# Rescheduling the shared expert around the routed-expert loop: group 3 moved into the early phase, two PSUM banks for the activation transpose, new weighing turns

A Trainium2 kernel in raw Bass, reviewed for correctness before it was run.

## The reference

~~~python
import numpy as np
import jax
import jax.numpy as jnp
def _softmax(x, axis=-1):
    return jax.nn.softmax(x, axis=axis)
def _gelu(x):
    return jax.nn.gelu(x, approximate=True)
def _silu(x):
    return jax.nn.silu(x)
def _sigmoid(x):
    return jax.nn.sigmoid(x)
def _layernorm(x, axis=-1, eps=1e-05):
    m = jnp.mean(x, axis=axis, keepdims=True)
    v = jnp.var(x, axis=axis, keepdims=True)
    return (x - m) / jnp.sqrt(v + eps)
def _scatter_add(tgt, idx, src, axis=0):
    return tgt.at[idx].add(src)
def _segment_sum(src, seg, n):
    return jax.ops.segment_sum(src, seg, n)
kernel_name = 'mk_xattn_ffn_d1_seqx_r8_1b0d84'
def setup_inputs(seed: int=0):
    np.random.seed(seed)
    _w = jnp.asarray
    def _rec_inputs():
        import jax
        import jax.numpy as jnp
        _rk = jax.random.key(seed)
        x = -0.0005207 + 1.001 * jax.random.normal(jax.random.fold_in(_rk, 1), (64, 64, 256), jnp.float32)
        _lenS = 64 - jax.random.randint(jax.random.fold_in(_rk, 7), (64,), 0, max(1, 64 // 4) + 1, jnp.int32)
        _lenS2 = 64 - jax.random.randint(jax.random.fold_in(_rk, 8), (64,), 0, max(1, 64 // 4) + 1, jnp.int32)
        _ctx_2048P = jax.random.normal(jax.random.fold_in(_rk, 12), (64, 16, 256), jnp.float32)
        _ctx_2048c = jax.random.dirichlet(jax.random.fold_in(_rk, 512), 0.3 * jnp.ones((16,), jnp.float32), (64, 64))
        _ctx_2048t = jnp.einsum('bsk,bkd->bsd', _ctx_2048c, _ctx_2048P)
        _ctx_2048t = _ctx_2048t * jax.lax.rsqrt(jnp.mean(jnp.square(_ctx_2048t)) + 1e-12) * 0.953939
        ctx_2048 = -5.72187e-05 + 0.999849 * (_ctx_2048t + 0.3 * jax.random.normal(jax.random.fold_in(_rk, 612), (64, 64, 256), jnp.float32))
        _validS = jnp.arange(64)[None, :] < _lenS[:, None]
        _validS2 = jnp.arange(64)[None, :] < _lenS2[:, None]
        _causal = jnp.tril(jnp.ones((64, 64), dtype=bool))
        mask_BxSx4224_bf0 = jnp.logical_not(jnp.ones((64, 64, 528), dtype=bool))
        return (x, ctx_2048, mask_BxSx4224_bf0)
    x, ctx_2048, mask_BxSx4224_bf0 = _rec_inputs()
    def _L0_xattn_setup():
        import jax, jax.numpy as jnp
        import numpy as np
        import math
        DIM = 256
        B, Q_LEN, KV_LEN = (8, 128, 512)
        key = jax.random.key(seed)
        ks = jax.random.split(key, 8)
        x = jax.random.normal(ks[0], (B, Q_LEN, DIM), dtype=jnp.float32)
        mask = jnp.zeros((B, Q_LEN, KV_LEN + Q_LEN), dtype=bool)
        k_cache = jax.random.normal(ks[1], (B, KV_LEN, DIM), dtype=jnp.float32)
        v_cache = jax.random.normal(ks[2], (B, KV_LEN, DIM), dtype=jnp.float32)
        scale = 1.0 / math.sqrt(DIM)
        wq = jax.random.normal(ks[3], (DIM, DIM), dtype=jnp.float32) * scale
        wk = jax.random.normal(ks[4], (DIM, DIM), dtype=jnp.float32) * scale
        wv = jax.random.normal(ks[5], (DIM, DIM), dtype=jnp.float32) * scale
        wo = jax.random.normal(ks[6], (DIM, DIM), dtype=jnp.float32) * scale
        return {'x': x, 'mask': mask, 'k_cache': k_cache, 'v_cache': v_cache, 'wq': wq, 'wk': wk, 'wv': wv, 'wo': wo}
    _L0_xattn_all = _L0_xattn_setup()
    _L0_xattn_in = {k: v for k, v in _L0_xattn_all.items() if k in ('wq', 'wk', 'wv', 'wo')}
    del _L0_xattn_all
    def _L0_ffn_setup():
        import jax, jax.numpy as jnp
        import numpy as np
        B, S, H = (1, 128, 256)
        E, F, FS = (32, 96, 512)
        TOP_K = 4
        SCALE = 0.02
        key = jax.random.key(seed)
        ks = jax.random.split(key, 9)
        return {'hidden_states': jax.random.normal(ks[0], (B, S, H), jnp.float32), 'router_weight': jax.random.normal(ks[1], (E, H), jnp.float32) * SCALE, 'w_gate': jax.random.normal(ks[2], (E, H, F), jnp.float32) * SCALE, 'w_up': jax.random.normal(ks[3], (E, H, F), jnp.float32) * SCALE, 'w_down': jax.random.normal(ks[4], (E, F, H), jnp.float32) * SCALE, 'sw_gate': jax.random.normal(ks[5], (H, FS), jnp.float32) * SCALE, 'sw_up': jax.random.normal(ks[6], (H, FS), jnp.float32) * SCALE, 'sw_down': jax.random.normal(ks[7], (FS, H), jnp.float32) * SCALE, 'sgate_w': jax.random.normal(ks[8], (H, 1), jnp.float32) * SCALE}
    _L0_ffn_all = _L0_ffn_setup()
    _L0_ffn_in = {k: v for k, v in _L0_ffn_all.items() if k in ('router_weight', 'w_gate', 'w_up', 'w_down', 'sw_gate', 'sw_up', 'sw_down', 'sgate_w')}
    del _L0_ffn_all
    return {'x': x, 'ctx_2048': ctx_2048, 'mask_BxSx4224_bf0': mask_BxSx4224_bf0, 'L0_xattn_wq': _L0_xattn_in['wq'], 'L0_xattn_wk': _L0_xattn_in['wk'], 'L0_xattn_wv': _L0_xattn_in['wv'], 'L0_xattn_wo': _L0_xattn_in['wo'], 'L0_ffn_router_weight': _L0_ffn_in['router_weight'], 'L0_ffn_w_gate': _L0_ffn_in['w_gate'], 'L0_ffn_w_up': _L0_ffn_in['w_up'], 'L0_ffn_w_down': _L0_ffn_in['w_down'], 'L0_ffn_sw_gate': _L0_ffn_in['sw_gate'], 'L0_ffn_sw_up': _L0_ffn_in['sw_up'], 'L0_ffn_sw_down': _L0_ffn_in['sw_down'], 'L0_ffn_sgate_w': _L0_ffn_in['sgate_w']}
def reference(x, ctx_2048, mask_BxSx4224_bf0, L0_xattn_wq, L0_xattn_wk, L0_xattn_wv, L0_xattn_wo, L0_ffn_router_weight, L0_ffn_w_gate, L0_ffn_w_up, L0_ffn_w_down, L0_ffn_sw_gate, L0_ffn_sw_up, L0_ffn_sw_down, L0_ffn_sgate_w):
    import jax
    import jax.numpy as jnp
    def _L0_xattn_ref(x, mask, k_cache, v_cache, wq, wk, wv, wo):
        import jax, jax.numpy as jnp
        import numpy as np
        import math
        DIM = 256
        B, Q_LEN, KV_LEN = (8, 128, 512)
        q = jnp.einsum('bsd,ed->bse', x, wq)
        k_new = jnp.einsum('bsd,ed->bse', x, wk)
        v_new = jnp.einsum('bsd,ed->bse', x, wv)
        k = jnp.concatenate([k_cache, k_new], axis=1)
        v = jnp.concatenate([v_cache, v_new], axis=1)
        scale = 1.0 / math.sqrt(q.shape[-1])
        scores = jnp.einsum('bqd,bkd->bqk', q, k) * scale
        attn = jax.nn.softmax(scores, axis=-1)
        out = jnp.einsum('bqk,bkd->bqd', attn, v)
        return jnp.einsum('bqd,ed->bqe', out, wo)
    def _L0_ffn_ref(hidden_states, router_weight, w_gate, w_up, w_down, sw_gate, sw_up, sw_down, sgate_w):
        import jax, jax.numpy as jnp
        import numpy as np
        B, S, H = (1, 128, 256)
        E, F, FS = (32, 96, 512)
        TOP_K = 4
        SCALE = 0.02
        b, s, h = hidden_states.shape
        x = hidden_states.reshape(-1, h)
        T = x.shape[0]
        logits = x @ router_weight.T
        probs = jax.nn.softmax(logits.astype(jnp.float32), axis=-1)
        topv, topi = jax.lax.top_k(probs, TOP_K)
        topv = topv / jnp.sum(topv, axis=-1, keepdims=True)
        topv = topv.astype(probs.dtype)
        combine = jnp.zeros((T, E), probs.dtype).at[jnp.arange(T)[:, None], topi].add(topv)
        g = jnp.einsum('th,ehf->etf', x, w_gate)
        u = jnp.einsum('th,ehf->etf', x, w_up)
        act = jax.nn.silu(g) * u
        out = jnp.einsum('te,etf,efh->th', combine, act, w_down)
        shared = jax.nn.silu(x @ sw_gate) * (x @ sw_up) @ sw_down
        out = out + jax.nn.sigmoid(x @ sgate_w) * shared
        return out.reshape(b, s, h)
    x = x + _L0_xattn_ref(_layernorm(x, axis=-1), mask_BxSx4224_bf0, ctx_2048, ctx_2048, L0_xattn_wq, L0_xattn_wk, L0_xattn_wv, L0_xattn_wo)
    x = x + _L0_ffn_ref(_layernorm(x, axis=-1), L0_ffn_router_weight, L0_ffn_w_gate, L0_ffn_w_up, L0_ffn_w_down, L0_ffn_sw_gate, L0_ffn_sw_up, L0_ffn_sw_down, L0_ffn_sgate_w)
    return x
_drawn_inputs = setup_inputs
def setup_inputs(seed=0):
    import zlib
    import numpy as np
    out = dict(_drawn_inputs(seed))
    spreads = {}
    factors = {'L0_ffn_router_weight': 8.0,
     'L0_ffn_w_gate': 8.0,
     'L0_ffn_w_up': 8.0,
     'L0_ffn_w_down': 8.0,
     'L0_ffn_sw_gate': 4.911,
     'L0_ffn_sw_up': 4.829,
     'L0_ffn_sw_down': 4.861,
     'L0_ffn_sgate_w': 8.0}
    for name, (base, spread) in spreads.items():
        noise = np.random.default_rng([zlib.crc32(name.encode()), seed]).standard_normal(out[name].shape)
        drawn = base * np.exp(spread * noise) if base else spread * noise
        out[name] = jnp.asarray(drawn.astype(out[name].dtype))
    for name, factor in factors.items():
        out[name] = (out[name] * factor).astype(out[name].dtype)
    return out
~~~

## The kernel before

This version passed the check below.

Parts that the change does not touch are left out, as marked.

~~~python
from contextlib import ExitStack
import numpy as np
import concourse.bass as bass
from concourse import mybir
ALU = mybir.AluOpType
ACT = mybir.ActivationFunctionType
AXIS = mybir.AxisListType
F32 = mybir.dt.float32
F32R = mybir.dt.float32r
BF16 = mybir.dt.bfloat16
F16 = mybir.dt.float16
I32 = mybir.dt.int32
U32 = mybir.dt.uint32
P = 128
D = 256
DC = D // P
SEQ = 64
EXPERTS = 32
TOP = 4
F = 96
FS = 512
QUARTER = 32
EPS = 1e-5
SCALE = 1.0 / 16.0
ROW = D + 2 * TOP
RING = 6
BLOCK_SCATTERS = 2 * TOP
def build_xattn_moe(nc, x, ctx, ctx_t, wq_t, wk_t, wv_t, wo_t, router_t, w_gate_up, w_down,
                    sw_gate_up, sw_down, sent, returned, out):
    tokens = x.shape[0]
    tiles = tokens // P
    blocks = tiles // 2
    slot_tiles = (tokens * TOP + QUARTER * EXPERTS) // P
    whole_tiles = (tokens * TOP - (P - QUARTER) * EXPERTS) // P
    mixed_tiles = slot_tiles - whole_tiles
    columns = whole_tiles + 4 * mixed_tiles
    pairs = slot_tiles // 2
    groups = tokens // 512
    GT = 4
    FB = FS // P
    EARLY = 3
    SENT_A_STEP = 7
    HEADS = 4
    DOWNS = 4
    YR = 4
    FIRST_MIXED = 3
    LEAD = 2 * FIRST_MIXED
    assert blocks >= RING and pairs % 4 == 0 and tokens * TOP == tiles * P * TOP
    assert whole_tiles == LEAD + 3 * mixed_tiles + 2 and EARLY * 512 >= 4 * 2 * DC * F
    x_v = x.rearrange("(t p) d -> p t d", p=P)
    ctx_v = ctx.rearrange("(q k) d -> k q d", k=SEQ)
    ctx_t_v = ctx_t.rearrange("(c p) t -> p c t", p=P)
    out_v = out.rearrange("(t p) d -> p t d", p=P)
    sent_head = sent[0:EXPERTS * tokens].rearrange("(e r) w -> r e w", r=tokens)[0:P]
    returned_v = returned[P * slot_tiles:P * slot_tiles + tokens * TOP].rearrange("(t p k) d -> p t k d", p=P, k=TOP)
    with ExitStack() as stack:
        def sb(name, shape, dt=F32):
            return stack.enter_context(nc.sbuf_tensor(name, shape, dt))
        def sem(name):
            return stack.enter_context(nc.semaphore(name))
        def under(*parts):
            with ExitStack() as passing:
                return [passing.enter_context(nc.sbuf_tensor(name, [P, words], dt))
                        for name, words, dt in parts]
        def by_chunk(which, n=0):
            return which[:, n * DC * D:(n + 1) * DC * D].rearrange("p (c e) -> p c e", c=DC)
        def by_tile(which, n=0):
            return which[:, n * 2 * D:(n + 1) * 2 * D].rearrange("p (j d) -> p j d", j=2)
        resid = sb("resid", [P, tiles, D])
        hnt = sb("hnt", [P, DC, tokens])
        w_gu = sb("w_gu", [P, DC, EXPERTS, 2 * F])
# ... lines 72 to 156 left out
        ones_e = sb("ones_e", [EXPERTS, P])
        region = sb("region", [EXPERTS, 1])
        lane = sb("lane", [EXPERTS, 1])
        lanes_after = sb("lanes_after", [P, 1])
        lanes_mixed = sb("lanes_mixed", [P, 1])
        slot_no = sb("slot_no", [P, slot_tiles])
        count_ci = sb("count_ci", [EXPERTS, 1], I32)
        padded_ci = sb("padded_ci", [EXPERTS, 2], I32)
        padded_c = sb("padded_c", [EXPERTS, 2])
        last_c = sb("last_c", [EXPERTS, 2])
        ends_c = sb("ends_c", [EXPERTS, 2])
        starts_c = sb("starts_c", [EXPERTS, 2])
        shift_c = sb("shift_c", [EXPERTS, 2])
        meant = sb("meant", [P, 4, TOP])
        meant_no = sb("meant_no", [P, 4, TOP])
        back_to = sb("back_to", [P, 4])
        back = sb("back", [P, slot_tiles], I32)
        psum = [stack.enter_context(nc.psum_tensor(f"bank{i}", [P, 512], F32)) for i in range(8)]
        b_t, b_q, b_k, b_v, b_s, b_p, b_o, b_y = psum
        scores = b_s[:, 0:256].rearrange("p (j s k) -> p j s k", j=2, s=2)
        logit_view = b_p[:, 256:256 + 2 * (EXPERTS + 1)].rearrange("p (j e) -> p j e", j=2)
        pos_bank = b_p[:, 324:324 + 2 * EXPERTS]
        pos_view = pos_bank.rearrange("p (j e) -> p j e", j=2)
        count_view = b_p[0:EXPERTS, 400:401]
        ends_view = b_p[0:EXPERTS, 404:406]
        total_view = b_p[0:EXPERTS, 408:409]
        from_view, new_view = b_p[:, 0:columns], b_p[:, columns:2 * columns]
        gt_banks = (b_t, b_p)
        gu_views = [bank[:, 0:4 * F].rearrange("p (s f) -> p s f", s=2) for bank in (b_q, b_o)]
        down_banks = (b_k, b_y)
        gate_banks, up_banks, sum_banks = (b_q, b_s), (b_v, b_k), (b_y, b_o)
        S = {n: sem(n) for n in (
            "consts", "dve_consts", "no_rows", "shared_w", "expert_w", "down_w",
            "x_stats", "x_moments", "x_var", "rstd_ready", "xn_ready", "xnt_psum", "xnt_ready", "xnt_lo_ready",
            "w_hi_ready", "w_lo_ready",
            "q_psum", "qt_ready", "k_psum", "kt_ready", "v_psum", "v_ready",
            "scores_psum", "negmax_ready", "probs_ready", "probst_psum", "probst_ready",
            "o_psum", "o_ready", "ot_psum", "ot_ready", "ot_lo_ready", "y_psum", "rinv_ready", "attended",
            "h_stats_s", "h_moments_s", "h_var_s", "hn_ready", "hnt_psum", "hnt_ready",
            "logits_psum", "logits_ready", "numbered", "named_ready", "breath", "top_val_ready", "top_idx_ready",
            "onehot_ready", "chosen_ready", "taken_ready", "pos_psum", "pos_read", "slot_ready",
            "count_psum", "ends_psum", "table_psum", "route_dve", "route_act", "tables_ready",
            "gt_psum", "gt_ready", "gu_psum", "gate_e_ready", "act_e_ready",
            "act_et_psum", "act_et_ready", "down_psum", "down_ready",
            "gu_copied", "rounded", "dn_copied_act", "dn_copied_dve",
            "meant_ready", "meant_no_ready", "back_to_ready", "back_ready",
            "sg_psum", "su_psum", "silu_ready", "shared_act", "shared_psum", "unit_psum", "shared_added",
            "pick_step", "out_done")}
        w_in = [sem(f"{w}_in") for w in ("wq", "wk", "wv", "wo", "router")]
        x_in = [sem(f"x_in{u}") for u in range(2)]
        ctx_in = [sem(f"ctx_in{u}") for u in range(2)]
        ctxt_in = [sem(f"ctxt_in{u}") for u in range(2)]
        rows_sent = [sem(f"rows_sent{u}") for u in range(RING)]
        tile_in = [sem(f"tile_in{u}") for u in range(RING)]
        down_sent = [sem(f"down_sent{u}") for u in range(DOWNS)]
        picked_in = [sem(f"picked_in{u}") for u in range(YR)]
        AMID, BEHIND = EARLY, EARLY + 1
        POOL_CONSTS = 17
        IDENT_MADE = 5
        WARMING = 24
        WARMING_ON = 3
        DVE_CONSTS = 2
        MARK = {"diffs": 1, "padded": 8, "from": 31, "gate_den": 35}
        def wait(eng, name, count):
            if count > 0:
                eng.wait_ge(S[name], count)
        def there(b):
            return 0 <= b < blocks
        def tile_of(t):
            return resid[:, t, :]
        def unit_after(pair):
            k = (pair - 4) // 5
            return k if (pair - 4) % 5 == 0 and 0 <= k < 2 * FB + GT else None
        def mixed(pair):
            return (pair - FIRST_MIXED) % 2 == 0 and 0 <= (pair - FIRST_MIXED) // 2 < mixed_tiles
        def mixed_until(pair):
            return min(max((pair - FIRST_MIXED) // 2 + 1, 0), mixed_tiles)
        def column_of(pair):
            return 2 * pair + 3 * mixed_until(pair - 1)
        def tile_loads(pair):
            return sum(5 if mixed(p) else 2 for p in range(pair % RING, pair + 1, RING))
        def quarter(q):
            return slice(QUARTER * q, QUARTER * q + QUARTER)
        def sums_until(g):
            return g - (1 if g > AMID else 0)
        TURNS = ((0, 1, 0, 3), (1, 1, 0, 3), (1, 1, 0, 2), (1, 1, 1, 0))
        assert len(TURNS) == groups - BEHIND and sum(map(sum, TURNS)) == tiles // 2
        def weighed_by(g, f):
            done = sum(map(sum, TURNS[:max(g - BEHIND, 0)]))
            return done + (sum(TURNS[g - BEHIND][:f + 1]) if g >= BEHIND else 0)
        block = stack.enter_context(nc.Block())
        @block.sync
        def _(sp):
            def load_x(b):
                u, n = b % 2, b // 2
                if n > 0:
                    sp.wait_ge(x_in[u], 16 * n)
                sp.dma_start(resid[:, 2 * b:2 * b + 2, :], x_v[:, 2 * b:2 * b + 2, :]) \
                    .then_inc(x_in[u], 16)
            def load_ctx_t(b):
                wait(sp, "scores_psum", b - 1)
                sp.dma_start(ctxt_sb[b % 2], ctx_t_v[:, :, 256 * b:256 * b + 256]) \
                    .then_inc(ctxt_in[b % 2], 16)
            def load_ctx(b):
                wait(sp, "o_psum", b - 1)
                sp.dma_start(values[b % 2][0:SEQ, :, :], ctx_v[:, 4 * b:4 * b + 4, :]).then_inc(ctx_in[b % 2], 16)
            def load_experts(n):
                e = EXPERTS // blocks
                sp.dma_start(w_gu[:, :, e * n:e * n + e, :], w_gate_up[:, :, e * n:e * n + e, :]) \
                    .then_inc(S["expert_w"], 16)
            load_x(0)
            for n in range(-2, blocks):
                if there(n + 3):
                    load_x(n + 3)
                if there(n + 2):
                    load_ctx_t(n + 2)
# ... lines 273 to 294 left out
            for pair in range(pairs):
                u = pair % RING
                first, size = column_of(pair), QUARTER if mixed(pair) else P
                _, at = nc.values_load_multi_w_load_instructions(
                    tile_row[0:1, first:first + (5 if mixed(pair) else 2)], engines=[mybir.EngineType.SP],
                    min_val=0, max_val=EXPERTS * tokens - size,
                    skip_runtime_bounds_check_because="a tile's first row is a row of an expert's "
# ... lines 302 to 315 left out
            sp.wait_ge(S["pick_step"], TOP * tiles)
            for t in range(tiles - GT, tiles):
                sp.wait_ge(S["shared_added"], t + 1)
                sp.dma_start(out_v[:, t, :], tile_of(t)).then_inc(S["out_done"], 16)
            sp.wait_ge(S["out_done"], 16 * (groups - 1 + GT))
        @block.gpsimd
        def _(pool):
# ... lines 323 to 353 left out
            def inverse_roots(n):
                first, last = (0 if there(n + 2) else 2), (4 if there(n - 3) else 2)
                if first < last:
                    wait(pool, "x_var", min(n + 3, blocks))
# ... lines 358 to 366 left out
            def send():
# ... lines 368 to 375 left out
                pool.indirect_dma_start(
                    out=sent,
                    out_offset=bass.IndirectOffsetOnAxis(ap=slot[:, 2 * b + j, k:k + 1], axis=0),
                    in_=rows[:, u, j, :], in_offset=None).then_inc(rows_sent[u], 16)
            def breathe(times):
                for _ in range(times):
# ... lines 382 to 384 left out
            def may_send(n):
                return sent_now[0] < len(sends) and sends[sent_now[0]][0] <= n
            for n in range(-2, blocks + 5):
                for turn in range(SENT_A_STEP):
                    if may_send(n - 7 if turn < 4 else n - 6):
                        send()
                        if n > blocks:
# ... lines 392 to 398 left out
            for pair in range(pairs):
# ... lines 400 to 402 left out
                for s in range(2):
# ... lines 404 to 406 left out
                    pool.indirect_dma_start(
                        out=returned,
                        out_offset=bass.IndirectOffsetOnAxis(ap=back[:, t:t + 1], axis=0),
                        in_=down_e[u][:, s, :], in_offset=None).then_inc(down_sent[u], 16)
        @block.scalar
        def _(act):
# ... lines 413 to 526 left out
            def copy_gate_up(pair):
                if pair == FIRST_MIXED:
                    act.wait_ge(S["su_psum"], FB * EARLY)
                    act.wait_ge(S["expert_w"], 16 * blocks)
                wait(act, "gu_psum", pair - 1 if pair > FIRST_MIXED else 0)
                for q in range(4):
                    last = act.copy(gu_copy[:, q, :, :],
# ... lines 534 to 536 left out
            def copy_down(pair):
                if pair == FIRST_MIXED:
                    act.wait_ge(S["down_w"], 16)
                wait(act, "down_psum", pair - 1 if pair > FIRST_MIXED else 0)
                for q in (2, 3):
                    last = act.copy(dn_copy[:, q, :], w_dn[:, bass.ds(copied_e[pair][q], 1), :]
# ... lines 543 to 547 left out
            for pair in range(pairs):
# ... lines 549 to 558 left out
                if k is not None and k < 2 * FB and k % 2 == 0:
                    wait(act, "sg_psum", FB * AMID + k // 2 + 1)
                    act.activation(act_t[:, k // 2, :], b_s[:, :], ACT.Silu).then_inc(S["silu_ready"], 1)
            def store(g):
                act.wait_ge(S["pick_step"], TOP * GT * (g + 1))
                act.wait_ge(S["shared_added"], GT * (g + 1))
                act.dma_start(out_v[:, GT * g:GT * (g + 1), :], resid[:, GT * g:GT * (g + 1), :]) \
                    .then_inc(S["out_done"], 16)
# ... lines 567 to 578 left out
        def _(pe):
# ... lines 580 to 585 left out
            pe.wait_ge(S["dve_consts"], DVE_CONSTS)
            def three_products(out_view, column, stationary, moving, late_sem=None, count=0):
                terms = [(0, 0), (0, 1), (1, 0)] if column else [(0, 0), (1, 0), (0, 1)]
                for n, (s_part, m_part) in enumerate(terms):
# ... lines 590 to 611 left out
            def last_down(g):
                wait(pe, "shared_added", GT * g)
                for f in range(FB):
                    wait(pe, "shared_act", FB * g + f + 1)
# ... lines 616 to 622 left out
            def shared_down(g):
                wait(pe, "shared_added", GT * g)
                for f in range(FB):
                    wait(pe, "shared_act", FB * g + f + 1)
# ... lines 627 to 643 left out
            for n in range(-1, blocks + 5):
# ... lines 645 to 676 left out
                if there(n):
# ... lines 678 to 680 left out
                    for j in range(2):
                        last = three_products(
                            b_v[:, 256 * j:256 * j + 256], True,
                            lambda part, c: (xnt_hi, xnt_lo)[part][:, c, P * j:P * j + P],
                            lambda part, c: (w_hi[2], w_lo[2])[part][:, c, :])
                    last.then_inc(S["v_psum"], 1)
                if 0 <= n - blocks < FB:
                    wait(pe, "v_ready", blocks)
                    wait(pe, "shared_act", n - blocks)
                    shared_products(0, n - blocks, b_v, FS, "su_psum")
                if there(n - 4):
                    b = n - 4
# ... lines 693 to 780 left out
            pe.matmul(count_view, taken[blocks % 2][:, 0, :], ones_h[:, 0:1], start=True, stop=True) \
                .then_inc(S["count_psum"], 1)
            for g in range(1, EARLY):
                for f in range(FB):
                    shared_gate_up(g, f)
                    if g == 1 and f == 0:
                        pe.wait_ge(S["route_dve"], MARK["padded"])
                        pe.matmul(ends_view, upto[:, :], padded_c[:, :], start=True, stop=True)
                        pe.matmul(total_view, ones_e[:, 0:EXPERTS], padded_c[:, 0:1],
                                  start=True, stop=True).then_inc(S["ends_psum"], 1)
                    if g == 1 and f == 1:
                        pe.wait_ge(S["route_dve"], MARK["from"])
                        pe.matmul(from_view, ones_e[:, :], tile_from, start=True, stop=True)
# ... lines 794 to 809 left out
                    last.then_inc(S["gt_psum"], 1)
            def experts_of(pair):
                first = column_of(pair) + (4 if mixed(pair) else 0)
                _, values = nc.values_load_multi_w_load_instructions(
                    tile_expert[0:1, first:first + (1 if mixed(pair) else 2)], engines=[mybir.EngineType.PE],
                    min_val=0, max_val=EXPERTS - 1,
                    skip_runtime_bounds_check_because="a tile's first row over the rows of a region "
                                                      "is the number of an expert")
                return values
            def expert_up(pair, e):
                wait(pe, "gt_ready", pair + 1)
                wait(pe, "act_e_ready", pair - 1)
                view, rows_t = gu_views[pair % 2], gt[pair % 2]
                for s in (1, 0):
                    if s == 0 and mixed(pair):
                        wait(pe, "gu_copied", mixed_until(pair))
                    for c in range(DC):
                        if s == 0 and mixed(pair):
                            for q in range(4):
                                last = pe.matmul(view[quarter(q), 0, :], rows_t[:, 0, c, quarter(q)],
                                                 gu_copy[:, q, c, :], start=(c == 0), stop=(c == DC - 1),
                                                 tile_position=(0, QUARTER * q))
                        else:
                            last = pe.matmul(view[:, s, :], rows_t[:, s, c, :],
                                             w_gu[:, c, bass.ds(e[s - 2 + len(e)], 1), :]
                                             .rearrange("p e f -> p (e f)"),
                                             start=(c == 0), stop=(c == DC - 1))
                last.then_inc(S["gu_psum"], 1)
            def expert_act_transpose(pair):
                wait(pe, "act_e_ready", pair + 1)
                wait(pe, "act_et_ready", pair)
                for s in range(2):
                    last = pe.transpose(b_v[0:F, P * s:P * s + P].bitcast(F32R),
                                        act_e_r[pair % 2][:, s, :], ident_r[:, :])
                last.then_inc(S["act_et_psum"], 1)
            def expert_down(pair, e):
                wait(pe, "down_ready", pair - 1)
                wait(pe, "act_et_ready", pair + 1)
                bank, act = down_banks[pair % 2], act_et[pair % 3]
                if mixed(pair):
                    wait(pe, "dn_copied_act", mixed_until(pair))
                    wait(pe, "dn_copied_dve", mixed_until(pair))
                for s in range(2):
                    if s == 0 and mixed(pair):
                        for q in range(4):
                            pe.matmul(bank[quarter(q), 0:D], act[:, 0, quarter(q)], dn_copy[:, q, :],
                                      start=True, stop=True, tile_position=(0, QUARTER * q))
                    else:
                        last = pe.matmul(bank[:, D * s:D * s + D], act[:, s, :],
                                         w_dn[:, bass.ds(e[s - 2 + len(e)], 1), :].rearrange("p e d -> p (e d)"),
                                         start=True, stop=True)
                last.then_inc(S["down_psum"], 1)
            def shared_unit(k):
                g, f, t = AMID, k // 2, k - 2 * FB
                if t >= 0:
                    wait(pe, "shared_act", FB * g + FB)
                    wait(pe, "shared_added", GT * g + t)
                    for f in range(FB):
                        last = pe.matmul(b_s[:, 0:256], act_t[:, f, P * t:P * t + P], ws_d[:, f, :],
                                         start=(f == 0), stop=(f == FB - 1))
                    last.then_inc(S["unit_psum"], 1)
                elif k % 2 == 0:
                    wait(pe, "shared_psum", g)
                    wait(pe, "silu_ready", FB * g + f)
                    wait(pe, "shared_act", FB * g + f)
                    shared_products(g, f, b_s, 0, "sg_psum")
                else:
                    wait(pe, "silu_ready", FB * g + f + 1)
                    shared_products(g, f, b_s, FS, "su_psum")
            expert_transpose(0)
            expert_transpose(1)
            e = [experts_of(0), experts_of(1)]
            expert_up(0, e[0])
            pe.wait_ge(S["shared_added"], GT * EARLY)
            for pair in range(pairs):
                ahead = pair + 2 < pairs
# ... lines 886 to 892 left out
                if pair > 2:
                    expert_down(pair - 3, e[pair - 3])
                if unit_after(pair) is not None:
                    shared_unit(unit_after(pair))
            expert_act_transpose(pairs - 1)
            expert_down(pairs - 3, e[pairs - 3])
            pe.wait_ge(S["shared_added"], GT * BEHIND)
            shared_gate(BEHIND, 0)
            expert_down(pairs - 2, e[pairs - 2])
            shared_gate(BEHIND, 1)
            expert_down(pairs - 1, e[pairs - 1])
            shared_up(BEHIND, 0)
            pe.wait_ge(S["down_ready"], pairs - 1)
            shared_up(BEHIND, 1)
            pe.wait_ge(S["down_ready"], pairs)
            for g in range(BEHIND, groups):
                for f in range(2 if g == BEHIND else 0, FB):
                    shared_gate_up(g, f)
                if g < groups - 1:
                    shared_down(g)
                else:
                    last_down(g)
        @block.vector
        def _(dve):
# ... lines 917 to 927 left out
            def roots_until(n):
                return n + 3
            def add_eps(b, mo, mo_sem, first, var_sem):
                wait(dve, mo_sem, b + 1)
                dve.tensor_scalar(var_eps[:, first:first + 2], mo[:, :, 1], EPS, None, ALU.add) \
                    .then_inc(S[var_sem], 1)
            def weight_lo(n):
# ... lines 935 to 947 left out
            def drain_mul(f):
                wait(dve, "silu_ready", f + 1)
                wait(dve, "su_psum", f + 1)
                dve.tensor_tensor(act_t[:, f, :], b_v[:, :], act_t[:, f, :], ALU.mult) \
                    .then_inc(S["shared_act"], 1)
            def shared_add(g):
                wait(dve, "shared_psum", sums_until(g) + 1)
                for t in range(GT):
                    if g == groups - 1 and t == 2:
                        dve.wait_ge(S["shared_psum"], sums_until(g) + 2)
                    tile = tile_of(GT * g + t)
                    dve.scalar_tensor_tensor(
                        tile, sum_banks[t // 2][:, 256 * (t % 2):256 * (t % 2) + 256],
                        shared_gate[:, GT * g + t:GT * g + t + 1], tile, ALU.mult, ALU.add) \
                        .then_inc(S["shared_added"], 1)
            for n in range(-2, blocks + 6):
# ... lines 964 to 1085 left out
            made = [0]
            def made_by(ins, mark=None):
                ins.then_inc(S["route_dve"], 1)
                made[0] += 1
                if mark is not None:
                    assert MARK[mark] == made[0], (mark, made[0])
                return made[0]
            def after(count):
                dve.wait_ge(S["route_dve"], count)
# ... lines 1095 to 1118 left out
            dve.wait_ge(S["ends_psum"], 1)
            made_by(dve.tensor_scalar(ends_c[:, :], ends_view, float(P * whole_tiles), None, ALU.subtract))
            after(made[0])
            n = made_by(dve.tensor_tensor(ends_c[:, 1:2], ends_c[:, 1:2], total_view, ALU.add))
            after(n)
            n = made_by(dve.tensor_tensor(starts_c[:, :], ends_c[:, :], padded_c[:, :], ALU.subtract))
            after(n)
            n = made_by(dve.tensor_scalar(shift_c[:, :], starts_c[:, :], region[:, :], None, ALU.subtract))
            after(n)
            made_by(dve.tensor_tensor(shift_c[:, 1:2], shift_c[:, 1:2], padded_c[:, 0:1], ALU.subtract))
            made_by(dve.tensor_scalar(tile_here, tile_no, starts_c[:, 0:1], None, ALU.is_ge))
            n = made_by(dve.tensor_scalar(mixed_here[:, narrow], tile_no[:, narrow], starts_c[:, 1:2], None,
                                          ALU.is_ge))
            after(n)
# ... lines 1133 to 1163 left out
            def in_place(table, lo, hi):
                return table[:, lo:hi].rearrange("p (g s) -> p g s", g=mixed_tiles)
            middle = slice(LEAD, LEAD + 3 * mixed_tiles)
            turns = in_place(tile_row, LEAD, columns - 2)
# ... lines 1168 to 1175 left out
            for q in range(4):
                last = dve.tensor_scalar(lanes_mixed[quarter(q), :], lanes_after[quarter(q), :],
                                         float(QUARTER * q - F), None, ALU.add)
            last.then_inc(S["tables_ready"], 1)
            dve.wait_ge(S["tables_ready"], 5)
            dve.tensor_scalar(expert_of, row_of, tokens.bit_length() - 1, None,
                              ALU.logical_shift_right).then_inc(S["tables_ready"], 1)
            dve.tensor_scalar(tile_expert, tile_row, tokens.bit_length() - 1, None,
                              ALU.logical_shift_right).then_inc(S["tables_ready"], 1)
            dve.wait_ge(S["tables_ready"], 7)
            dve.tensor_scalar(tile_named, expert_of, 1.0, None, ALU.add) \
                .then_inc(S["tables_ready"], 1)
            dve.wait_ge(S["tables_ready"], 9)
            def owned(place, news, lanes, names):
                return dve.scalar_tensor_tensor(place, news, lanes, names, ALU.is_gt, ALU.mult)
            places = in_place(tile_owner, LEAD, slot_tiles - 2)
            owned(tile_owner[:, 0:LEAD], new_view[:, 0:LEAD], lanes_after[:, :], tile_named[:, 0:LEAD])
# ... lines 1193 to 1198 left out
                             in_place(new_view[quarter(q), :], whole_tiles, columns)[:, :, q],
                             lanes_mixed[quarter(q), :],
                             in_place(tile_named[quarter(q), :], whole_tiles, columns)[:, :, q])
            last.then_inc(S["tables_ready"], 1)
            dve.wait_ge(S["route_act"], 2)
            made_by(dve.tensor_reduce(top_sum[:, :], combine[:, :, :], AXIS.X, ALU.add))
            n = made_by(dve.tensor_scalar(gate_den[:, :], gate_den[:, :], 1.0, None, ALU.add))
            after(n)
            n = made_by(dve.reciprocal(shared_gate[:, :], gate_den[:, :]))
            made_by(dve.reciprocal(top_sum[:, :], top_sum[:, :]), "gate_den")
            after(made[0])
            made_by(dve.tensor_tensor(combine[:, :, :], combine[:, :, :],
                                      top_sum[:, :].unsqueeze(2).broadcast_to([P, tiles, TOP]),
                                      ALU.mult))
            shared_add(0)
            for g in range(1, EARLY):
                for f in range(2 if g == 1 else 0, FB):
                    shared_mul(g, f)
                if g + 1 < EARLY:
                    shared_add(g)
            dve.wait_ge(S["tables_ready"], 10)
            shared_add(EARLY - 1)
            def expert_act(pair):
                wait(dve, "gate_e_ready", pair + 1)
                dve.tensor_tensor(act_e[pair % 2], gu_views[pair % 2][:, :, F:2 * F], act_e[pair % 2],
                                  ALU.mult).then_inc(S["act_e_ready"], 1)
            def expert_act_copy(pair):
                wait(dve, "down_psum", pair - 2)
                wait(dve, "act_et_psum", pair + 1)
                dve.tensor_copy(act_et[pair % 3].rearrange("p s q -> p (s q)"),
                                b_v[0:F, 0:2 * P]) \
                    .then_inc(S["act_et_ready"], 1)
            def expert_down_copy(pair):
                u = pair % DOWNS
                if pair >= DOWNS:
                    dve.wait_ge(down_sent[u], 32 * (pair // DOWNS))
                wait(dve, "down_psum", pair + 1)
                dve.tensor_copy(down_e[u].rearrange("p s d -> p (s d)"), down_banks[pair % 2][:, :]) \
                    .then_inc(S["down_ready"], 1)
            def back_of(half, step):
                u = 2 * half % RING
                first = 4 * half
                meta = loaded[:, u:u + 2, :, D:ROW].bitcast(F32).rearrange("p u s w -> p (u s) w")
                if step == 0:
                    for v in range(2):
                        dve.wait_ge(tile_in[u + v], 16 * tile_loads(2 * half + v))
                    wait(dve, "meant_no_ready", half)
                    dve.tensor_tensor(meant[:, :, :], meta[:, :, 0:TOP],
                                      tile_owner[:, first:first + 4].unsqueeze(2)
                                      .broadcast_to([P, 4, TOP]), ALU.is_equal) \
                        .then_inc(S["meant_ready"], 1)
                if step == 1:
                    wait(dve, "meant_ready", half + 1)
                    wait(dve, "back_ready", half)
                    dve.tensor_tensor(meant_no[:, :, :], meant[:, :, :], meta[:, :, TOP:2 * TOP],
                                      ALU.mult).then_inc(S["meant_no_ready"], 1)
                if step == 2:
                    wait(dve, "meant_no_ready", half + 1)
                    dve.tensor_reduce(back_to[:, :], meant_no[:, :, :], AXIS.X, ALU.add) \
                        .then_inc(S["back_to_ready"], 1)
                if step == 3:
# ... lines 1260 to 1263 left out
            def unit_add(t):
                wait(dve, "unit_psum", t + 1)
                tile = tile_of(GT * AMID + t)
                dve.scalar_tensor_tensor(tile, b_s[:, 0:256], shared_gate[:, GT * AMID + t:GT * AMID + t + 1],
                                         tile, ALU.mult, ALU.add).then_inc(S["shared_added"], 1)
            copied_e = {}
            def experts_to_copy(pair):
                first = column_of(pair)
                more = 7 if mixed(pair + 2) else 0
                _, values = nc.values_load_multi_w_load_instructions(
                    tile_expert[0:1, first:first + 2 + more], engines=[mybir.EngineType.DVE],
# ... lines 1275 to 1278 left out
            def copy_down(pair):
                if pair == FIRST_MIXED:
                    dve.wait_ge(S["down_w"], 16)
                wait(dve, "down_psum", pair - 1 if pair > FIRST_MIXED else 0)
                for q in (0, 1):
                    last = dve.tensor_copy(dn_copy[:, q, :], w_dn[:, bass.ds(copied_e[pair][q], 1), :]
                                           .rearrange("f e d -> f (e d)"))
                last.then_inc(S["dn_copied_dve"], 1)
            for pair in range(pairs):
# ... lines 1288 to 1303 left out
                k = unit_after(pair - 1)
                if k is not None and k < 2 * FB and k % 2 == 1:
                    f = k // 2
                    wait(dve, "silu_ready", FB * AMID + f + 1)
                    wait(dve, "su_psum", FB * AMID + f + 1)
                    dve.tensor_tensor(act_t[:, f, :], b_s[:, :], act_t[:, f, :], ALU.mult) \
                        .then_inc(S["shared_act"], 1)
                if k is not None and k >= 2 * FB:
                    unit_add(k - 2 * FB)
            expert_down_copy(pairs - 4)
# ... lines 1314 to 1317 left out
            def weigh(i, g):
                wait(dve, "shared_added", GT * g)
                dve.wait_ge(picked_in[i % YR], 16 * (i // YR + 1))
                for k in range(TOP):
# ... lines 1322 to 1329 left out
            weighed = 0
            for g in range(BEHIND, groups):
                for f in range(FB):
                    shared_mul(g, f)
# ... lines 1334 to 1338 left out
_OUT = ((64, 64, 256), "float32")
def kernel(x, ctx_2048, mask_BxSx4224_bf0, L0_xattn_wq, L0_xattn_wk, L0_xattn_wv, L0_xattn_wo,
# ... lines 1341 to 1344 left out
    def laid(a):
        return np.ascontiguousarray(a)
    width = x.shape[-1]
    xs = np.asarray(x).reshape(-1, width)
# ... lines 1349 to 1368 left out
    args = {name: nc.dram_tensor(name, a.shape, mybir.dt.from_np(a.dtype), kind="ExternalInput").ap()
            for name, a in arrays.items()}
    tokens = xs.shape[0]
    sent = nc.dram_tensor("sent", (EXPERTS * tokens + P, ROW), F32, kind="Internal").ap()
    returned = nc.dram_tensor("returned", (2 * tokens * TOP + EXPERTS * P, width), F32, kind="Internal").ap()
    out = nc.dram_tensor("out", (tokens, width), F32, kind="ExternalOutput").ap()
    build_xattn_moe(nc, **args, sent=sent, returned=returned, out=out)
    r = run_bass_kernel_spmd(nc, [arrays], core_ids=[0])
    return r.results[0]["out"].reshape(_OUT[0])
~~~

## The change

The shared FFN's fourth token group used to be computed in small units between routed-expert pairs, through bank `b_s`. The change computes it with the other early groups (`EARLY = 4`, `AMID = groups`, `unit_after` returning None), so the pair loop carries only routed work. That frees `b_s`, and the transpose of the expert activations now alternates between `b_v` and `b_s`, so PE may transpose one pair while VectorE still copies the previous one. `TURNS` is rebalanced to spread the final weighing of returned rows over the last four groups.

~~~diff
--- before.py
+++ after.py
@@ -37,9 +37,9 @@
     pairs = slot_tiles // 2
     groups = tokens // 512
     GT = 4
     FB = FS // P
-    EARLY = 3
+    EARLY = 4
     SENT_A_STEP = 7
     HEADS = 4
     DOWNS = 4
     YR = 4
@@ -183,8 +183,9 @@
         from_view, new_view = b_p[:, 0:columns], b_p[:, columns:2 * columns]
         gt_banks = (b_t, b_p)
         gu_views = [bank[:, 0:4 * F].rearrange("p (s f) -> p s f", s=2) for bank in (b_q, b_o)]
         down_banks = (b_k, b_y)
+        act_banks = (b_v, b_s)
         gate_banks, up_banks, sum_banks = (b_q, b_s), (b_v, b_k), (b_y, b_o)
         S = {n: sem(n) for n in (
             "consts", "dve_consts", "no_rows", "shared_w", "expert_w", "down_w",
             "x_stats", "x_moments", "x_var", "rstd_ready", "xn_ready", "xnt_psum", "xnt_ready", "xnt_lo_ready",
@@ -209,9 +210,9 @@
         rows_sent = [sem(f"rows_sent{u}") for u in range(RING)]
         tile_in = [sem(f"tile_in{u}") for u in range(RING)]
         down_sent = [sem(f"down_sent{u}") for u in range(DOWNS)]
         picked_in = [sem(f"picked_in{u}") for u in range(YR)]
-        AMID, BEHIND = EARLY, EARLY + 1
+        AMID, BEHIND = groups, EARLY
         POOL_CONSTS = 17
         IDENT_MADE = 5
         WARMING = 24
         WARMING_ON = 3
@@ -224,10 +225,9 @@
             return 0 <= b < blocks
         def tile_of(t):
             return resid[:, t, :]
         def unit_after(pair):
-            k = (pair - 4) // 5
-            return k if (pair - 4) % 5 == 0 and 0 <= k < 2 * FB + GT else None
+            return None
         def mixed(pair):
             return (pair - FIRST_MIXED) % 2 == 0 and 0 <= (pair - FIRST_MIXED) // 2 < mixed_tiles
         def mixed_until(pair):
             return min(max((pair - FIRST_MIXED) // 2 + 1, 0), mixed_tiles)
@@ -238,9 +238,9 @@
         def quarter(q):
             return slice(QUARTER * q, QUARTER * q + QUARTER)
         def sums_until(g):
             return g - (1 if g > AMID else 0)
-        TURNS = ((0, 1, 0, 3), (1, 1, 0, 3), (1, 1, 0, 2), (1, 1, 1, 0))
+        TURNS = ((0, 0, 1, 2), (1, 1, 1, 2), (1, 1, 1, 1), (1, 1, 1, 1))
         assert len(TURNS) == groups - BEHIND and sum(map(sum, TURNS)) == tiles // 2
         def weighed_by(g, f):
             done = sum(map(sum, TURNS[:max(g - BEHIND, 0)]))
             return done + (sum(TURNS[g - BEHIND][:f + 1]) if g >= BEHIND else 0)
@@ -836,11 +836,11 @@
                                              start=(c == 0), stop=(c == DC - 1))
                 last.then_inc(S["gu_psum"], 1)
             def expert_act_transpose(pair):
                 wait(pe, "act_e_ready", pair + 1)
-                wait(pe, "act_et_ready", pair)
+                wait(pe, "act_et_ready", pair - 1)
                 for s in range(2):
-                    last = pe.transpose(b_v[0:F, P * s:P * s + P].bitcast(F32R),
+                    last = pe.transpose(act_banks[pair % 2][0:F, P * s:P * s + P].bitcast(F32R),
                                         act_e_r[pair % 2][:, s, :], ident_r[:, :])
                 last.then_inc(S["act_et_psum"], 1)
             def expert_down(pair, e):
                 wait(pe, "down_ready", pair - 1)
@@ -1225,9 +1225,9 @@
             def expert_act_copy(pair):
                 wait(dve, "down_psum", pair - 2)
                 wait(dve, "act_et_psum", pair + 1)
                 dve.tensor_copy(act_et[pair % 3].rearrange("p s q -> p (s q)"),
-                                b_v[0:F, 0:2 * P]) \
+                                act_banks[pair % 2][0:F, 0:2 * P]) \
                     .then_inc(S["act_et_ready"], 1)
             def expert_down_copy(pair):
                 u = pair % DOWNS
                 if pair >= DOWNS:
~~~

## The check

The check is the build for the chip, then a run in the instruction-level simulator with its race detector on. The run must end, and the outputs must be finite and agree with the reference within bounds. The ways it can end:

A. it passes
B. a data race: two accesses to the same memory (SBUF, PSUM or DRAM) that nothing orders, a PSUM bank conflict among them
C. a semaphore race: a wait that different increments can meet, or an increment or clear that is not ordered with a wait and can change what the wait sees
D. deadlock or hang: instructions wait on each other for ever, whether the build finds the cycle, the simulator stops, or the run times out
E. NaN or inf turns up in an output or on the way
F. wrong values: finite, but they differ from the reference by more than the check allows
G. a read of memory that was never written or still holds another tile's data, or an access out of bounds
H. the build refuses the kernel: no space, an operand or instruction that the hardware rules do not allow, or a check of the builder such as low-precision accumulation
I. the chip stops the program with an error

## The review, before the run

Sizes: 4096 tokens, `tiles` 32, `blocks` 16, `pairs` 68, `groups` 8, `FB` = `GT` = 4.

**Builder asserts.** `EARLY * 512` is 2048, above the 1536 required. The new `TURNS` has four rows, equal to `groups - BEHIND`, and sums to 3+5+4+4 = 16 = `tiles // 2`. Safe.

**Semaphore totals.** With `AMID = 8`, `sums_until(g)` is g. `shared_psum` then gets one increment for each of groups 0 to 6, and `shared_add(7)` waits for 8 and 9. That fits `last_down` if it still increments twice, as the old version needed. `shared_added` reaches 16 after `shared_add(EARLY - 1)`, which meets both `GT * EARLY` and `GT * BEHIND`. `su_psum`, `silu_ready` and `shared_act` still count four per group in group order. `unit_psum` is no longer waited on. Safe.

**Reuse of `hnt` or copy space.** `copy_gate_up` waits for `su_psum >= FB * EARLY` = 16, now met before the pairs. Safe.

**Weighing.** New turns reach tiles 5, 15, 23 and 31 at the ends of groups 4 to 7. The old turns also weighed tiles of the group being added (tiles 24 and 25 in group 6), so no new kind of hazard appears. The ACT stores are partly hidden. `weighed_by` looks written to derive them from `TURNS`.

**Transpose banks in steady state.** Pair p writes `act_banks[p % 2]`, last read by the copy of p-2. That copy raises `act_et_ready` to p-1, which is exactly the new wait. `act_et` keeps three buffers and waits for `down_psum >= pair - 2`. At entry, `pe.wait_ge(S["shared_added"], GT * EARLY)` orders the early uses of `b_v` and `b_s` before the first transpose. Safe.

**Exit of the pair loop: least trust.** The tail of the PE program was not changed:

- `expert_act_transpose(pairs - 1)` is pair 67, which is odd, so it now writes `b_s`.
- `expert_act_copy(67)` on VectorE reads `b_s[0:96, 0:256]` and raises `act_et_ready` to 68.
- PE runs `expert_down(65)`, waits for `shared_added >= 16`, and runs `shared_gate(BEHIND, 0)` in `b_q`.
- `expert_down(66)` waits for `act_et_ready >= 67` and `down_ready >= 65`.
- `shared_gate(BEHIND, 1)` then writes all of `gate_banks[1]`, which is `b_s`.
- Only afterwards does `expert_down(67)` wait for `act_et_ready >= 68`.

So PE overwrites `b_s` knowing only that pairs 0 to 66 were copied. `shared_added >= 16` used to protect this place, because it covered the `unit_add` reads of `b_s`. That count is now met before the pair loop starts and orders nothing here.

`down_ready >= 65` is the only other candidate. It comes from `expert_down_copy(64)`, the first statement after VectorE's loop. The four hidden lines after it very likely hold `expert_act_copy(67)` and the last three down copies, so that count does not cover the read. A wait inside `shared_gate` would naturally be on `silu_ready`, up to 16, also met early.

The old order shows the intent: `shared_up(BEHIND, 0)` on `b_v` stands after `expert_down(pairs - 1)`, because `b_v` was then the only transpose bank. `b_s` has now taken the same role for odd pairs, and its first reuse was not moved behind that wait.

The Trainium skill's PSUM page says a TensorE write and a VectorE read of one bank and quadrant at once raise a collision. Here the bytes overlap too. In practice the copy would probably finish first, so values may be right, but a race detector that follows semaphores should report the pair.

**Numerics.** Same products and dtypes, with only a changed order of additions. Safe.

Chances: A 0.11, B 0.80, C 0.02, D 0.03, E 0.005, F 0.02, G 0.01, H 0.005, I 0.00.

Forecast: B.

## The result

The version failed with a data race.

~~~text
PsumBankConflict: PSUM bank conflict (core 0): PE WRITE(bank4) and the earlier DVE READ(bank4) both use PSUM bank 4, partitions 0-31, and nothing orders them: the earlier instruction is DVE instruction #974 and engine PE is only synchronized with DVE instructions through #973. Two engines may not access one 2048-byte PSUM bank within the same 32-partition quadrant at the same time, reads included and whether or not their bytes overlap (here partitions 0-95 on DVE and 0-127 on PE): the bank is one single-ported RAM per partition and the hardware does not arbitrate. On trn2 the NEFF runs to completion and NRT reports TRAINIUM_NC_ERROR_TYPE_PSUM_COLLISION (NRT_EXEC_COMPLETED_WITH_ERR, code 1004), a colliding read can return corrupted data and a colliding Activation or DVE write is mostly dropped; measured for every pairing of a PE write, an Activation read or write and a DVE read or write in one block, clean across quadrants and across banks. Order the two with a semaphore wait, or put them on different banks. (neuron-cc's scheduler fences such pairs, in a pass concourse does not run; Tile serializes the accesses to each PSUM bank.)
Prior Instruction I-15698 : DVE TensorCopy wait:S[act_et_psum]>=68 out=[dt.float32@slot_prod_set:[[256, 96], [1, 256]]] in=[dt.float32@bank4_set:[[512, 96], [1, 256]]]  update:S[act_et_ready]++1
Current Instruction I-12660 :  PE Matmult wait:S[silu_ready]>=16 out=[dt.float32@bank4_set:[[512, 128], [1, 512]]] in=[dt.float32@hnt_set+2048:[[8192, 128], [1, 512]], dt.float32@ws_gu_set+128:[[2048, 128], [1, 128]]] start_tensor_calc=True stop_tensor_calc=False tile_size=(128, 128) tile_position=(0, 0) 
  Fi
~~~

## The repair

A later version passed the same check. Against the failing version:

~~~diff
--- before.py
+++ after.py
@@ -893,18 +893,19 @@
                 if pair > 2:
                     expert_down(pair - 3, e[pair - 3])
                 if unit_after(pair) is not None:
                     shared_unit(unit_after(pair))
             expert_act_transpose(pairs - 1)
             expert_down(pairs - 3, e[pairs - 3])
             pe.wait_ge(S["shared_added"], GT * BEHIND)
             shared_gate(BEHIND, 0)
             expert_down(pairs - 2, e[pairs - 2])
+            wait(pe, "act_et_ready", pairs)
             shared_gate(BEHIND, 1)
             expert_down(pairs - 1, e[pairs - 1])
             shared_up(BEHIND, 0)
             pe.wait_ge(S["down_ready"], pairs - 1)
             shared_up(BEHIND, 1)
             pe.wait_ge(S["down_ready"], pairs)
             for g in range(BEHIND, groups):
                 for f in range(2 if g == BEHIND else 0, FB):
                     shared_gate_up(g, f)
~~~

## Why

The fault is in the end of the PE program, which the change left alone. Alternating the transpose bank broke the order that end relied on.

Bank 4 in the message is `b_s`, the fifth name in `b_t, b_q, b_k, b_v, b_s, b_p, b_o, b_y = psum`. The change adds `act_banks = (b_v, b_s)`. There are 68 pairs, so `expert_act_transpose(pairs - 1)` is pair 67, which is odd and now writes `b_s`.

**The reader.** The prior instruction is `DVE TensorCopy wait:S[act_et_psum]>=68`. `expert_act_copy(pair)` waits for `act_et_psum` at `pair + 1`, so this is the copy of pair 67. It reads 96 partitions by 256 columns of `b_s`, and on completion raises `act_et_ready` to 68.

**The writer.** The current instruction is a PE matmul that writes all 512 columns of bank 4. Its moving operand is `hnt_set+2048`, which is token 2048, the start of group 4 = `BEHIND`. Its stationary operand is `ws_gu_set+128`, which fits f = 1. This is `shared_gate(BEHIND, 1)`, since `gate_banks[1]` is `b_s`.

**What PE had waited for by then:**
- `S[silu_ready]>=16` is met by groups 0 to 3, all done before the pair loop.
- `pe.wait_ge(S["shared_added"], GT * BEHIND)` is a wait for 16. `shared_add(EARLY - 1)` on VectorE brings the count to 16 before the loop.
- `expert_down(66)` waits for `act_et_ready` 67 and `down_ready` 65.

None of these covers the copy of pair 67. The wait for `act_et_ready` 68 stands in `expert_down(pairs - 1)`, one line after the gate product. That agrees with "engine PE is only synchronized with DVE instructions through #973", the copy being #974.

The order was sound before the change. Every `expert_act_transpose` used `b_v`, and the bank's first reuse after the loop, `shared_up(BEHIND, 0)`, came after `expert_down(pairs - 1)`. `b_s` was last read by `unit_add`, and `GT * BEHIND` was then 16 = 12 early sums plus 4 unit sums. With `AMID, BEHIND = groups, EARLY` the number 16 stayed, but all 16 now come before the loop.

The repair is one line, `wait(pe, "act_et_ready", pairs)`, before `shared_gate(BEHIND, 1)`. `act_et_ready` rises once per copy and VectorE issues the copies in order, so 68 can only mean that the copy of pair 67 has completed. This cures the race; it does not merely quiet the checker.

The line adds no cycle. The copy needs `act_et_psum` 68 and `down_psum` 65, both raised by PE instructions that stand earlier in PE order. It leaves the same wait in `expert_down(pairs - 1)` already met.

`EARLY`, `TURNS`, `unit_after` and the relaxed `pair - 1` wait in `expert_act_transpose` stayed as they were, and the repaired version passed. The relaxed wait is right inside the loop: it covers the copy of pair - 2, the last reader of the same bank.

Moving `shared_gate(BEHIND, 1)` after `expert_down(pairs - 1)` should also order the two; not run.

The evidence does not settle which instruction #973 is, since the VectorE lines after `expert_down_copy(pairs - 4)` are left out. It also does not show whether any value came out wrong, and the message is cut off at its end.

## On a chip

It could do harm on a chip: the Trainium skill's PSUM page says that a TensorE write and a VectorE read of one bank and quadrant at the same time raise `PSUM_COLLISION`, end with status 1004 and can give the reader wrong data. Here the bytes overlap as well, so a matmul that lands early enough would also overwrite activations that the copy has yet to read. Whether the two would meet in time on silicon is shown by nothing above.

## The review in hindsight

The review was right in letter, bank and pair of instructions. The deciding step was to follow the unchanged tail with the new bank for pair 67 and to list what PE had waited for: "So PE overwrites `b_s` knowing only that pairs 0 to 66 were copied." It also saw that `shared_added >= 16` kept its number while losing its meaning, because all 16 increments now precede the pair loop. Its guess that the wait inside the gate product is on `silu_ready` at 16 is borne out by the tool's `wait:S[silu_ready]>=16`.

One remark had no support: "In practice the copy would probably finish first". No timing was worked out for it. If `expert_down_copy(64)` is directly followed by the copy of pair 67, the `down_ready` 65 that `expert_down(66)` waits for is raised before that copy completes, so the margin could be small. The forecast did not depend on the remark.

## What to carry to other kernels

When a producer is spread from one PSUM bank to two, find for each bank the first reuse after the loop and check that a wait before it covers the last reader of that bank, for the parity of the real trip count. A tail written for one bank may have its wait one statement too late for the other. When work moves to an earlier phase, recheck every wait on its counter: the same number can then be met before the accesses it used to order.
